# Silu on the Scalar engine for most expert slots, Tanh form kept in the attention softmax slots, and the softmax low half moved to GpSimd

A Trainium2 kernel in raw Bass, reviewed for correctness before it was run.

## The reference

~~~python
import numpy as np
import jax
import jax.numpy as jnp
def _softmax(x, axis=-1):
    return jax.nn.softmax(x, axis=axis)
def _gelu(x):
    return jax.nn.gelu(x, approximate=True)
def _silu(x):
    return jax.nn.silu(x)
def _sigmoid(x):
    return jax.nn.sigmoid(x)
def _layernorm(x, axis=-1, eps=1e-05):
    m = jnp.mean(x, axis=axis, keepdims=True)
    v = jnp.var(x, axis=axis, keepdims=True)
    return (x - m) / jnp.sqrt(v + eps)
def _scatter_add(tgt, idx, src, axis=0):
    return tgt.at[idx].add(src)
def _segment_sum(src, seg, n):
    return jax.ops.segment_sum(src, seg, n)
kernel_name = 'mk_macaron_d1_jaxref_r8_e97e4c'
def setup_inputs(seed: int=0):
    np.random.seed(seed)
    _w = jnp.asarray
    def _L0_attn_setup():
        import jax, jax.numpy as jnp
        import numpy as np
        EMB_DIM = 256
        NUM_HEADS = 16
        HEAD_DIM = EMB_DIM // NUM_HEADS
        B, T = (4, 256)
        key = jax.random.key(seed)
        ks = jax.random.split(key, 6)
        s = lambda fan_in: 1.0 / np.sqrt(fan_in)
        return {'x': jax.random.normal(ks[0], (B, T, EMB_DIM), dtype=jnp.float32), 'Wq': jax.random.normal(ks[1], (EMB_DIM, EMB_DIM), dtype=jnp.float32) * s(EMB_DIM), 'Wk': jax.random.normal(ks[2], (EMB_DIM, HEAD_DIM), dtype=jnp.float32) * s(EMB_DIM), 'Wv': jax.random.normal(ks[3], (EMB_DIM, HEAD_DIM), dtype=jnp.float32) * s(EMB_DIM), 'Wo': jax.random.normal(ks[4], (EMB_DIM, EMB_DIM), dtype=jnp.float32) * s(EMB_DIM), 'bo': jax.random.normal(ks[5], (EMB_DIM,), dtype=jnp.float32) * 0.01}
    _L0_attn_in = _L0_attn_setup()
    def _L0_ffn_setup():
        import jax, jax.numpy as jnp
        import numpy as np
        NUM_EXPERTS = 32
        TOP_K = 8
        SELECT_TOP_K = 4
        THRESHOLD = 0.5
        HIDDEN = 256
        D_FF = 96
        def _moe_forward(hidden_states, gate_weight, gate_up_proj, down_proj, similarity):
            B, S_len, H = hidden_states.shape
            E, K, Ssel = (NUM_EXPERTS, TOP_K, SELECT_TOP_K)
            x = hidden_states.reshape(-1, H)
            router_logits = x @ gate_weight.T
            router_probs = jax.nn.softmax(router_logits.astype(jnp.float32), axis=-1).astype(router_logits.dtype)
            router_top_value, router_indices = jax.lax.top_k(router_probs, K)
            routing_weights = router_top_value / jnp.clip(jnp.sum(router_top_value, axis=-1, keepdims=True), 1e-12, None)
            sim = similarity.astype(jnp.float32)
            sim = sim.at[jnp.arange(E), jnp.arange(E)].set(1.0)
            prim = router_indices[:, :Ssel]
            sec = router_indices[:, Ssel:]
            sim_cand = sim[sec[:, :, None], prim[:, None, :]]
            best_sim = jnp.max(sim_cand, axis=-1)
            best_i = jnp.argmax(sim_cand, axis=-1)
            prim_rep = jnp.broadcast_to(prim[:, None, :], sim_cand.shape)
            best_primary = jnp.take_along_axis(prim_rep, best_i[..., None], axis=-1)[..., 0]
            new_sec = jnp.where(best_sim < THRESHOLD, sec, best_primary) if THRESHOLD > 0.0 else best_primary
            rerouted_indices = jnp.concatenate([prim, new_sec], axis=1)
            combine = jnp.sum(jax.nn.one_hot(rerouted_indices, E, dtype=routing_weights.dtype) * routing_weights[..., None], axis=1)
            def expert_step(y, params):
                wgu, wd, cw = params
                gu = x @ wgu.T
                g, u = jnp.split(gu, 2, axis=-1)
                h = jax.nn.silu(g) * u
                y = y + h @ wd.T * cw[:, None]
                return (y, None)
            y0 = jnp.zeros_like(x)
            y, _ = jax.lax.scan(expert_step, y0, (gate_up_proj, down_proj, combine.T))
            return y.reshape(B, S_len, H)
        key = jax.random.key(seed)
        ks = jax.random.split(key, 5)
        hidden_states = jax.random.normal(ks[0], (4, 256, HIDDEN), dtype=jnp.float32)
        gate_weight = jax.random.normal(ks[1], (NUM_EXPERTS, HIDDEN), dtype=jnp.float32) * 0.02
        gate_up_proj = jax.random.normal(ks[2], (NUM_EXPERTS, 2 * D_FF, HIDDEN), dtype=jnp.float32) * 0.02
        down_proj = jax.random.normal(ks[3], (NUM_EXPERTS, HIDDEN, D_FF), dtype=jnp.float32) * 0.02
        similarity = jax.random.uniform(ks[4], (NUM_EXPERTS, NUM_EXPERTS), dtype=jnp.float32)
        return {'hidden_states': hidden_states, 'gate_weight': gate_weight, 'gate_up_proj': gate_up_proj, 'down_proj': down_proj, 'similarity': similarity}
    _L0_ffn_in = _L0_ffn_setup()
    _d = {'L0_attn_x': _L0_attn_in['x'], 'L0_attn_Wq': _L0_attn_in['Wq'], 'L0_attn_Wk': _L0_attn_in['Wk'], 'L0_attn_Wv': _L0_attn_in['Wv'], 'L0_attn_Wo': _L0_attn_in['Wo'], 'L0_attn_bo': _L0_attn_in['bo'], 'L0_ffn_gate_weight': _L0_ffn_in['gate_weight'], 'L0_ffn_gate_up_proj': _L0_ffn_in['gate_up_proj'], 'L0_ffn_down_proj': _L0_ffn_in['down_proj'], 'L0_ffn_similarity': _L0_ffn_in['similarity']}
    _x0 = _d['L0_attn_x']
    _d['L0_attn_x'] = jax.random.normal(jax.random.fold_in(jax.random.key(seed), 1), (4, 256, 256), dtype=_x0.dtype)
    del _x0
    return _d
def reference(L0_attn_x, L0_attn_Wq, L0_attn_Wk, L0_attn_Wv, L0_attn_Wo, L0_attn_bo, L0_ffn_gate_weight, L0_ffn_gate_up_proj, L0_ffn_down_proj, L0_ffn_similarity):
    def _L0_attn_ref(x, Wq, Wk, Wv, Wo, bo):
        import jax, jax.numpy as jnp
        import numpy as np
        EMB_DIM = 256
        NUM_HEADS = 16
        HEAD_DIM = EMB_DIM // NUM_HEADS
        B, T = (4, 256)
        Bsz, Tlen, C = x.shape
        H, D = (NUM_HEADS, HEAD_DIM)
        q = (x @ Wq).reshape(Bsz, Tlen, H, D)
        k = x @ Wk
        v = x @ Wv
        scores = jnp.einsum('bihd,bjd->bhij', q, k) / jnp.sqrt(jnp.float32(D))
        i = jnp.arange(Tlen)[:, None]
        j = jnp.arange(Tlen)[None, :]
        causal = j <= i
        scores = jnp.where(causal, scores, -jnp.inf)
        attn = jax.nn.softmax(scores, axis=-1)
        out = jnp.einsum('bhij,bjd->bihd', attn, v).reshape(Bsz, Tlen, C)
        return out @ Wo + bo
    def _L0_ffn_ref(hidden_states, gate_weight, gate_up_proj, down_proj, similarity):
        import jax, jax.numpy as jnp
        import numpy as np
        NUM_EXPERTS = 32
        TOP_K = 8
        SELECT_TOP_K = 4
        THRESHOLD = 0.5
        HIDDEN = 256
        D_FF = 96
        def _moe_forward(hidden_states, gate_weight, gate_up_proj, down_proj, similarity):
            B, S_len, H = hidden_states.shape
            E, K, Ssel = (NUM_EXPERTS, TOP_K, SELECT_TOP_K)
            x = hidden_states.reshape(-1, H)
            router_logits = x @ gate_weight.T
            router_probs = jax.nn.softmax(router_logits.astype(jnp.float32), axis=-1).astype(router_logits.dtype)
            router_top_value, router_indices = jax.lax.top_k(router_probs, K)
            routing_weights = router_top_value / jnp.clip(jnp.sum(router_top_value, axis=-1, keepdims=True), 1e-12, None)
            sim = similarity.astype(jnp.float32)
            sim = sim.at[jnp.arange(E), jnp.arange(E)].set(1.0)
            prim = router_indices[:, :Ssel]
            sec = router_indices[:, Ssel:]
            sim_cand = sim[sec[:, :, None], prim[:, None, :]]
            best_sim = jnp.max(sim_cand, axis=-1)
            best_i = jnp.argmax(sim_cand, axis=-1)
            prim_rep = jnp.broadcast_to(prim[:, None, :], sim_cand.shape)
            best_primary = jnp.take_along_axis(prim_rep, best_i[..., None], axis=-1)[..., 0]
            new_sec = jnp.where(best_sim < THRESHOLD, sec, best_primary) if THRESHOLD > 0.0 else best_primary
            rerouted_indices = jnp.concatenate([prim, new_sec], axis=1)
            combine = jnp.sum(jax.nn.one_hot(rerouted_indices, E, dtype=routing_weights.dtype) * routing_weights[..., None], axis=1)
            def expert_step(y, params):
                wgu, wd, cw = params
                gu = x @ wgu.T
                g, u = jnp.split(gu, 2, axis=-1)
                h = jax.nn.silu(g) * u
                y = y + h @ wd.T * cw[:, None]
                return (y, None)
            y0 = jnp.zeros_like(x)
            y, _ = jax.lax.scan(expert_step, y0, (gate_up_proj, down_proj, combine.T))
            return y.reshape(B, S_len, H)
        return _moe_forward(hidden_states, gate_weight, gate_up_proj, down_proj, similarity)
    x = L0_attn_x
    x = x + 0.5 * _L0_ffn_ref(_layernorm(x, axis=-1), L0_ffn_gate_weight, L0_ffn_gate_up_proj, L0_ffn_down_proj, L0_ffn_similarity)
    x = x + _L0_attn_ref(_layernorm(x, axis=-1), L0_attn_Wq, L0_attn_Wk, L0_attn_Wv, L0_attn_Wo, L0_attn_bo)
    x = x + 0.5 * _L0_ffn_ref(_layernorm(x, axis=-1), L0_ffn_gate_weight, L0_ffn_gate_up_proj, L0_ffn_down_proj, L0_ffn_similarity)
    return x
_drawn_inputs = setup_inputs
def setup_inputs(seed=0):
    import zlib
    import numpy as np
    out = dict(_drawn_inputs(seed))
    spreads = {}
    factors = {'L0_attn_bo': 5.537,
     'L0_ffn_gate_weight': 8.0,
     'L0_ffn_gate_up_proj': 8.0,
     'L0_ffn_down_proj': 8.0,
     'L0_ffn_similarity': 8.0}
    for name, (base, spread) in spreads.items():
        noise = np.random.default_rng([zlib.crc32(name.encode()), seed]).standard_normal(out[name].shape)
        drawn = base * np.exp(spread * noise) if base else spread * noise
        out[name] = jnp.asarray(drawn.astype(out[name].dtype))
    for name, factor in factors.items():
        out[name] = (out[name] * factor).astype(out[name].dtype)
    return out
~~~

## The kernel before

This version passed the check below.

Parts that the change does not touch are left out, as marked.

~~~python
import concourse.bass as bass
from concourse import mybir
from contextlib import ExitStack
P = 128
B, T, C = 4, 256, 256
NT = B * T // P
BT = T // P
KC = C // P
E, F = 32, 96
TOP, PRIM = 8, 4
SEC = TOP - PRIM
H, D = 16, 16
HB = P // D
EG = 4
G = E // EG
GC = EG * 2 * F
HC = GC // 2
FC = EG * F // P
RB = GC // P
STEPS = RB // 2 + FC
BIG = -1.0e30
EPS = 1e-5
HP = H // 2
HG = 4
VC = 3 * D + 1
SHIFT = 8.0
SMS = H // 4 + H // 2
MOVES = 3 * (H // HB)
PHASE = G * BT
ALL = 2 * B * PHASE
GU_BANKS = 3
JOBS_OF = {"GW": 1, "LNc": 1, "R1a": 1, "R1t": 1, "R2a": 1, "R2b0": 1, "R2b1": 1, "QK": 2, "SMT": 1,
           "OU1": 1, "OU2": 1, "PREP": 1} | {f"PS{w}": 2 for w in range(HP)} | {f"SM{m}": 1 for m in range(SMS)}
SPLIT = ("GW", "LNc", "QK", "PREP", "SMT")
PARTS = 4
LN = (("LNa", 0), ("LNb", 3), ("LNc", 6))
ROUTE = (("R1a", 9), ("R1t", 12), ("R1b", 15), ("R1c", 18), ("R2a", 21), ("R2b0", 24), ("R2b1", 25), ("R2c", 27), ("R2d", 30))
SM_AT, PS_AT = 22, 45
ATTEND = ((("QK", 10),) + tuple((f"SM{m}", SM_AT + m) for m in range(SMS)) + (("SMT", SM_AT + SMS),)
          + tuple((f"PS{w}", PS_AT + PARTS * w) for w in range(HP)) + tuple((f"PV{w}", PS_AT + PARTS * w + 3) for w in range(HP))
          + tuple((f"OUn{i}", PS_AT + PARTS * 2 * (i + 1)) for i in range(H // HG))
          + (("OU1", PS_AT + PARTS * HP + 2), ("OU2", PS_AT + PARTS * HP + 5)))
AGAIN = PS_AT + PARTS * HP + 8
FIRST_ROUTER = {1: 4, 2: 36, 3: 92}
PREP_PARTS = (0, 1, 3)
def make_schedule():
    before = [("LNa", 0), ("GW", 0), ("LNb", 0), ("LNc", 0), ("R1a", 0), ("PREP", 0), ("R1t", 0), ("PREP", 1),
              ("R1b", 0), ("R1c", 0), ("PREP", 2), ("R2a", 0), ("PREP", 3), ("R2b0", 0), ("R2b1", 0), ("PREP", 4), ("R2c", 0),
              ("PREP", 5), ("R2d", 0)]
    after = {}
    for b, start in FIRST_ROUTER.items():
        for name, off in LN + ROUTE:
            after.setdefault(start + off, []).append((name, b))
    for b in range(B):
        start = PARTS * (PHASE * (b + 1) + 2) - 1
        for name, off in LN:
            after.setdefault(start + off, []).append((name, B + b))
            after.setdefault(start + AGAIN + off, []).append((name, 2 * B + b))
        for name, off in ATTEND:
            after.setdefault(start + off, []).append((name, b))
        for name, off in ROUTE:
            after.setdefault(start + AGAIN + off, []).append((name, B + b))
    per_slot = len(PREP_PARTS)
    for m in range(STEPS * (G - 1)):
        after.setdefault(PARTS * (m // per_slot) + PREP_PARTS[m % per_slot], []).append(("PREP", STEPS + m))
    return before, after
BEFORE, AFTER = make_schedule()
PLAIN = (max(AFTER) // PARTS // BT + 1) * BT
ORDER = BEFORE + [step for part in sorted(AFTER) for step in AFTER[part]]
def buffer_users(names):
    users = [step for step in ORDER if step[0] in names]
    return dict(zip(users[1:], users))
WORK_BEFORE = buffer_users(("LNb", "LNc", "QK", "R2b0", "R2b1", "R2d", "OU1", "OU2"))
for partner, name in (("LNb", "LNc"), ("OU1", "OU2")):
    assert all(before[0] == partner for step, before in WORK_BEFORE.items() if step[0] == name)
for chain in (("LNa", "LNb", "LNc"), ("R1a", "R1t", "R1b", "R1c", "R2a", "R2b0", "R2b1", "R2c", "R2d")):
    assert all(before[0] == chain[chain.index(step[0]) - 1] for step, before in buffer_users(chain).items())
def number_jobs():
    job, copy, seq, jobs, copies, seen = {}, {}, {}, 0, 0, {}
    for step in ORDER:
        for i in range(JOBS_OF.get(step[0], 0)):
            job[step, i] = jobs
            jobs += 1
        if step[0] in SPLIT:
            copy[step] = copies
            copies += 1
        seq[step] = seen.get(step[0], 0)
        seen[step[0]] = seq[step] + 1
    return job, copy, seq
JOB, COPY, SEQ = number_jobs()
def phase_of(u):
    return u // PHASE % B, u % PHASE // BT, u % BT
def macaron(nc, x_in, wq, wk, wv, wo, bo, gate_w, gate_up, down, sim, out):
    f32, f32r, u32 = mybir.dt.float32, mybir.dt.float32r, mybir.dt.uint32
    bf16, f16 = mybir.dt.bfloat16, mybir.dt.float16
    ALU, ACT, AX = mybir.AluOpType, mybir.ActivationFunctionType, mybir.AxisListType.X
# ... lines 97 to 100 left out
    q_dram = nc.dram_tensor("q_dram", (B, 2, P, H // HB, T), f32, kind="Internal").ap()
    with ExitStack() as ctx:
        def sb(name, shape, dt, stack=ctx):
            return stack.enter_context(nc.sbuf_tensor(name, shape, dt))
        def sem(name):
            return ctx.enter_context(nc.semaphore(name))
# ... lines 107 to 120 left out
        qs = sb("qs", [P, H, T], f32r)
        probs = sb("probs", [P, 3 * T], f32)
        p_hi, p_lo = sb("p_hi", [P, 3 * T], f16), sb("p_lo", [P, 3 * T], f16)
        work = sb("work", [P, 2, 2 * T], f32)
        xn = work[:, 0, :].rearrange("p (i c) -> p i c", i=BT)
# ... lines 126 to 163 left out
        def bank(name):
            return ctx.enter_context(nc.psum_tensor(name, [P, 512], f32))
        gu_banks = [bank(f"gu{i}") for i in range(GU_BANKS)]
        tr_bank, dn_bank, pv_bank = bank("tr"), bank("dn"), bank("pv")
        job_banks = [bank("job0"), bank("job1")]
        gu_banks.append(job_banks[0])
        pv = pv_bank[:, 0:BT * HG * VC].rearrange("p (i h d) -> p i h d", i=BT, h=HG)
        x_loaded = [sem(f"x_loaded{b}") for b in range(B)]
        gate_loaded, sim_loaded = sem("gate_loaded"), sem("sim_loaded")
        raw_loaded, wo_loaded = sem("raw_loaded"), sem("wo_loaded")
        gu_loaded, d_loaded = sem("gu_loaded"), sem("d_loaded")
        q_out, q_moved, max_moved, out_stored = sem("q_out"), sem("q_moved"), sem("max_moved"), sem("out_stored")
        pool_chain, sim_cleared = sem("pool_chain"), sem("sim_cleared")
        ident_ready, consts_ready, attn_w_ready = sem("ident_ready"), sem("consts_ready"), sem("attn_w_ready")
        dve_chain = sem("dve_chain")
        job_filled = sem("job_filled")
        job_copied = sem("job_copied")
        job_drained = [sem("job_drained0"), sem("job_drained1")]
        var_ready, rstd_ready, xn_ready = sem("var_ready"), sem("rstd_ready"), sem("xn_ready")
        router_exp, onehot_ready, cw_ready = sem("router_exp"), sem("onehot_ready"), sem("cw_ready")
        p_hi_ready, p_ready, v_ready = sem("p_hi_ready"), sem("p_ready"), sem("v_ready")
        probs_used, pv_read = sem("probs_used"), sem("pv_read")
        gu_done, tanh_done = sem("gu_done"), sem("tanh_done")
        silu_done, h_ready = sem("silu_done"), sem("h_ready")
        tr_done, ht_hi_ready, ht_ready = sem("tr_done"), sem("ht_hi_ready"), sem("ht_ready")
        dn_done, x_added = sem("dn_done"), sem("x_added")
        block = ctx.enter_context(nc.Block())
        def base(b):
            return 64 * (b % 2)
        def filled(eng, step, i=0):
            eng.wait_ge(job_filled, JOB[step, i] + 1)
        def drained(eng, step, i=0):
            j = JOB[step, i]
            eng.wait_ge(job_drained[j % 2], j // 2 + 1)
        def job_bank(step, i=0):
            return job_banks[JOB[step, i] % 2][:, :]
        def drained_sem(step, i=0):
            return job_drained[JOB[step, i] % 2]
        def prep_parts(s, bank_):
            if s < RB // 2:
                return [(raw_gu[:, 2 * s + r, k * P:(k + 1) * P], bank_[:, (k * 2 + r) * P:(k * 2 + r + 1) * P])
                        for k in range(KC) for r in range(2)]
            j = s - RB // 2
            flat = raw_d[:, :, :, :].rearrange("p k e f -> p k (e f)")
            return [(flat[:, k, j * P:(j + 1) * P], bank_[:, k * P:(k + 1) * P]) for k in range(KC)]
# ... lines 209 to 214 left out
        def sm_chunk(m):
            return (0, 4 * m, 4, P) if m < H // 4 else (1, 2 * (m - H // 4), 2, T)
        def work_free(eng, me):
            prev = WORK_BEFORE.get(me)
# ... lines 219 to 227 left out
            elif name == "QK":
                eng.wait_ge(q_out, 32 * (n + 1))
        def walk(part, step, plain_group, last):
            def slot(u, loop):
                for q in range(PARTS):
                    part(q, u, *phase_of(u), loop)
                    for name, n in AFTER.get(PARTS * u + q, ()):
                        step(name, n)
            for name, n in BEFORE:
# ... lines 237 to 250 left out
        def _(sp):
# ... lines 252 to 270 left out
            for b in range(B):
# ... lines 272 to 274 left out
                if b >= 2:
                    sp.wait_ge(probs_used, HP * (b - 1))
                for m, part in enumerate((q_hi, q_lo)):
                    sp.dma_start(q_dram[b, m].rearrange("p a t -> p (a t)"), part.bitcast(f32)).then_inc(q_out, 16)
                sp.wait_ge(q_out, 32 * (b + 1))
                for row, m in ((0, 0), (D, 1), (2 * D, 0)):
# ... lines 281 to 284 left out
                for m, part in enumerate((neg_hi, neg_lo)):
                    row = base(b) + 3 * D + m
                    sp.dma_start(qs[row:row + 1, :, :].bitcast(f32), part.bitcast(f32)).then_inc(max_moved, 16)
            for t in range(NT):
                b, i = t // BT, t % BT
                sp.wait_ge(x_added, PHASE * (B + b + 1) - BT + i + 1)
                sp.dma_start(out_rows[:, t, :], x[:, t, :]).then_inc(out_stored, 16)
            sp.wait_ge(out_stored, 16 * NT)
        @block.gpsimd
        def _(pool):
            steps = [0]
            def link(ins):
                steps[0] += 1
                ins.then_inc(pool_chain, 1)
                pool.wait_ge(pool_chain, steps[0])
            def rsqrt(n):
                pool.wait_ge(var_ready, n + 1)
                nc.gpsimd.tensor_tensor(rstd[:], var_eps[:], minus_half[:], ALU.pow).then_inc(rstd_ready, 1)
            nc.gpsimd.memset(sim_bd[:], 0.0).then_inc(sim_cleared, 1)
            link(nc.gpsimd.memset(ident[:], 0.0))
            link(nc.gpsimd.memset(minus_half[:], -0.5))
            link(nc.gpsimd.affine_select(out=ident[:], in_=ident[:], compare_op=ALU.not_equal, fill=1.0,
                                         base=0, pattern=[[-1, P]], channel_multiplier=1))
            nc.gpsimd.tensor_copy(ident_b[:], ident[:]).then_inc(ident_ready, 1)
            link(nc.gpsimd.iota(iota[:], pattern=[[1, E]], base=0, channel_multiplier=0,
                                allow_small_or_imprecise_dtypes=True))
            for r in range(PRIM):
                link(nc.gpsimd.memset(rank[:, r:r + 1], float(PRIM - r)))
            link(nc.gpsimd.memset(ones_row, 1.0))
            rsqrt(0)
            pool.wait_ge(sim_loaded, 16 * SEC)
            nc.gpsimd.affine_select(out=sim_bd[:], in_=sim_bd[:], compare_op=ALU.not_equal, fill=1.0,
                                    base=0, pattern=[[-1, P]], channel_multiplier=1).then_inc(consts_ready, 1)
            link(nc.gpsimd.memset(hide_q[:], 0.0))
            link(nc.gpsimd.affine_select(out=hide_q[:], in_=hide_q[:], compare_op=ALU.is_ge, fill=BIG,
                                         base=0, pattern=[[1, P]], channel_multiplier=-1))
            link(nc.gpsimd.memset(hide_k[:], 0.0))
            link(nc.gpsimd.affine_select(out=hide_k[:], in_=hide_k[:], compare_op=ALU.is_ge, fill=BIG,
                                         base=0, pattern=[[-1, P]], channel_multiplier=1))
            link(nc.gpsimd.memset(v3[:, :, :, 3 * D:VC], 1.0))
            link(nc.gpsimd.memset(ks[32:64, :].bitcast(f32), 1.0))
            link(nc.gpsimd.memset(ks[96:128, :].bitcast(f32), 1.0))
            pool.wait_ge(raw_loaded, 16 * 3)
            link(nc.gpsimd.memset(wk_hi[:].bitcast(f32), 0.0))
            link(nc.gpsimd.memset(wk_lo[:].bitcast(f32), 0.0))
            raw = probs[:, 0:KC * C].rearrange("p (k n) -> p k n", k=KC)
            raw_kv = probs[:, KC * C:KC * (C + 2 * D)].rearrange("p (k n) -> p k n", k=KC)
            link(nc.gpsimd.tensor_copy(wq_hi[:], raw))
            link(nc.gpsimd.tensor_tensor(wq_lo[:], raw, wq_hi[:].bitcast(f32), ALU.subtract))
            link(nc.gpsimd.tensor_copy(wv_hi[:], raw_kv[:, :, D:2 * D]))
            link(nc.gpsimd.tensor_tensor(wv_lo[:], raw_kv[:, :, D:2 * D], wv_hi[:].bitcast(f32), ALU.subtract))
            for n in (0, 1, 2, 4, 5, 6):
                cols = slice(n * D, (n + 1) * D)
                link(nc.gpsimd.tensor_copy(wk_hi[:, :, cols], raw_kv[:, :, 0:D]))
                last = nc.gpsimd.tensor_tensor(wk_lo[:, :, cols], raw_kv[:, :, 0:D],
                                               wk_hi[:, :, cols].bitcast(f32), ALU.subtract)
                if n == 6:
                    last.then_inc(attn_w_ready, 1)
                else:
                    link(last)
            def split_v(n):
                drained(pool, ("QK", n), 1)
                if n >= 2:
                    pool.wait_ge(probs_used, HP * (n - 1))
                a, b, c = (v3[:, n % 2, :, m * D:(m + 1) * D] for m in range(3))
                link(nc.gpsimd.tensor_copy(a, v_raw[:]))
                link(nc.gpsimd.tensor_tensor(v_raw[:], v_raw[:], a, ALU.subtract))
                link(nc.gpsimd.tensor_copy(b, v_raw[:]))
                nc.gpsimd.tensor_tensor(c, v_raw[:], b, ALU.subtract).then_inc(v_ready, 1)
            for name, n in ORDER[1:]:
                if name == "LNa":
                    rsqrt(SEQ[name, n])
                elif name == "QK":
                    split_v(n)
        @block.scalar
        def _(act):
            def copy(out_, in_, scale=1.0):
                return nc.scalar.activation(out_, in_, ACT.Copy, scale=scale)
            act.dma_start(attn[0:E, 0, :], gate_w).then_inc(gate_loaded, 16)
            act.wait_ge(sim_cleared, 1)
            for n in range(SEC):
                act.dma_start(sim_bd[n * E:(n + 1) * E, n * E:(n + 1) * E], sim).then_inc(sim_loaded, 16)
            def step(name, n):
                me = (name, n)
                if name == "PREP":
                    filled(act, me)
                    o, i = prep_out(wgu_hi, wd_hi, n, job_bank(me))
                    copy(o, i).then_inc(job_copied, 1)
                elif name == "GW":
                    filled(act, me)
                    copy(gw_hi[:].rearrange("p k e -> p (k e)"), job_bank(me)[:, 0:KC * E]).then_inc(job_copied, 1)
                elif name == "LNc":
                    filled(act, me)
                    cols = slice(T * (n % B), T * (n % B + 1))
# ... lines 379 to 391 left out
                elif name == "QK":
                    filled(act, me, 0)
                    work_free(act, me)
                    copy(q_hi, job_bank(me, 0), scale=D ** -0.5).then_inc(job_copied, 1)
                elif name == "SMT":
                    filled(act, me)
                    if n >= 1:
                        act.wait_ge(max_moved, 32 * n)
                    nc.scalar.activation(neg_hi, job_bank(me)[0:H, 0:T], ACT.Copy, bias=SHIFT).then_inc(job_copied, 1)
                elif name[0:2] == "PS":
                    w = int(name[2:])
                    if n == 0 and w == 0:
                        act.wait_ge(attn_w_ready, 1)
                    for half, (lo, hi) in enumerate(((0, 2 * T), (2 * T, 3 * T))):
                        filled(act, me, half)
                        if half == 0 and HP * n + w >= 1:
                            act.wait_ge(p_ready, HP * n + w)
                        nc.scalar.activation(probs[:, lo:hi], job_bank(me, half)[:, 0:hi - lo], ACT.Exp)\
                            .then_inc(drained_sem(me, half), 1)
                    for half in range(2):
                        drained(act, me, half)
                    if HP * n + w >= 1:
                        act.wait_ge(probs_used, HP * n + w)
                    copy(p_hi[:], probs[:]).then_inc(p_hi_ready, 1)
                elif name == "OU1":
                    filled(act, me)
                    work_free(act, me)
                    copy(attn_t, job_bank(me).rearrange("p (i n) -> p i n", i=BT)).then_inc(drained_sem(me), 1)
            def gate(a, u, i, loop):
                act.wait_ge(gu_done, u * 2 + a + 1)
                if a == 0 and not (isinstance(u, int) and u < 2):
                    act.wait_ge(tr_done, u - 1)
                src = gu_banks[(2 * i + a) if loop else (2 * u + a) % GU_BANKS]
                gate_cols = src[:, 0:HC].rearrange("p (e n) -> p e n", e=2)[:, :, 0:F]
                nc.scalar.activation(h[:, i, 2 * a:2 * a + 2, :], gate_cols, ACT.Tanh, scale=0.5).then_inc(tanh_done, 1)
            def keep_hi(u, i):
                act.wait_ge(tr_done, u + 1)
                if not (isinstance(u, int) and u < 2):
                    act.wait_ge(dn_done, u - 1)
                copy(ht_hi[:, i, :], tr_bank[:, 0:FC * P]).then_inc(ht_hi_ready, 1)
            def part(q, u, b, g, i, loop):
                if q < 2:
                    gate(q, u, i, loop)
                elif q == 2 and not (isinstance(u, int) and u < 1):
                    keep_hi(u - 1, 1 - i)
            def plain_group(u0, b, g0):
                with act.Fori(g0, G) as g:
                    for i in range(BT):
                        for q in range(PARTS):
                            part(q, g * BT + (u0 + i), b, g, i, True)
            walk(part, step, plain_group, lambda: keep_hi(ALL - 1, 1))
        @block.vector
        def _(dve):
            steps = [0]
            V = nc.vector
            def link(ins):
# ... lines 448 to 451 left out
            def choose(n, b, oh, w8):
                link(V.tensor_reduce(best[:], cand[:], AX, ALU.max))
                link(V.tensor_tensor(pick[:], cand[:], best[:, :, :, None].to_broadcast(four), ALU.is_equal))
                link(V.tensor_tensor(pick[:], pick[:], rank[:, None, None, :].to_broadcast(four), ALU.mult))
                V.tensor_scalar(best[:], best[:], 0.5, None, ALU.is_ge)
                link(V.tensor_reduce(gain[:], pick[:], AX, ALU.max))
                V.tensor_tensor(moved[:], best[:], w8[:, :, PRIM:TOP], ALU.mult)
                link(V.tensor_tensor(pick[:], pick[:], gain[:, :, :, None].to_broadcast(four), ALU.is_equal))
                V.tensor_tensor(slot_w[:, :, PRIM:TOP], w8[:, :, PRIM:TOP], moved[:], ALU.subtract)
                link(V.tensor_tensor(pick[:], pick[:], moved[:, :, :, None].to_broadcast(four), ALU.mult))
                link(V.tensor_reduce(gain[:], pick[:].rearrange("p i j k -> p i k j"), AX, ALU.add))
                link(V.tensor_tensor(slot_w[:, :, 0:PRIM], w8[:, :, 0:PRIM], gain[:], ALU.add))
            def compare(me, i, oh):
                prod4 = prod.rearrange("p (j k e) -> p j k e", j=SEC, k=PRIM)
                rows = job_bank(me)[:, 0:P].rearrange("p (j e) -> p j e", j=SEC)
                V.tensor_tensor(prod4, rows[:, :, None, :].to_broadcast([P, SEC, PRIM, E]),
                                oh[:, i, None, 0:PRIM, :].to_broadcast([P, SEC, PRIM, E]), ALU.mult)\
                    .then_inc(drained_sem(me), 1)
                drained(dve, me)
                link(V.tensor_reduce(cand[:, i], prod4, AX, ALU.add))
            def step(name, n):
                me = (name, n)
                b, oh, w8 = n % B, onehot[:], top[:]
                if name == "PREP":
                    dve.wait_ge(job_copied, COPY[me] + 1)
                    o, i = prep_out(wgu_lo, wd_lo, n, job_bank(me))
                    o_hi, _ = prep_out(wgu_hi, wd_hi, n, job_bank(me))
                    V.tensor_tensor(o, i, o_hi.bitcast(f32), ALU.subtract).then_inc(drained_sem(me), 1)
                elif name == "GW":
                    dve.wait_ge(job_copied, COPY[me] + 1)
# ... lines 482 to 484 left out
                elif name == "LNa":
                    if n < B:
                        dve.wait_ge(x_loaded[b], 16)
                    elif n < 2 * B:
                        dve.wait_ge(x_added, PHASE * (b + 1))
                    else:
                        drained(dve, ("OU2", b))
# ... lines 492 to 496 left out
                    link(ins)
                    V.tensor_scalar(var_eps[:], mv[:, :, 1], EPS, None, ALU.add).then_inc(var_ready, 1)
                elif name == "LNb":
                    dve.wait_ge(rstd_ready, SEQ[me] + 1)
# ... lines 501 to 505 left out
                elif name == "LNc":
                    dve.wait_ge(job_copied, COPY[me] + 1)
                    cols = slice(T * b, T * (b + 1))
                    V.tensor_tensor(xt_lo[:, :, cols], job_bank(me).rearrange("p (k n) -> p k n", k=KC),
                                    xt_hi[:, :, cols].bitcast(f32), ALU.subtract).then_inc(drained_sem(me), 1)
                    drained(dve, me)
                elif name == "R1t":
# ... lines 513 to 517 left out
                elif name == "R1b":
                    dve.wait_ge(router_exp, n + 1)
                    link(V.tensor_reduce(total[:], pr[:], AX, ALU.add))
                    link(V.reciprocal(total[:], total[:]))
                    link(V.tensor_tensor(pr[:], pr[:], total[:, :, None].to_broadcast([P, BT, E]), ALU.mult))
                    for i in range(BT):
                        ins = V.max(w8[:, i, :], pr[:, i, :])
# ... lines 525 to 529 left out
                elif name == "R1c":
                    if n == 0:
                        dve.wait_ge(consts_ready, 1)
                    V.tensor_tensor(oh, top_f[:, :, :, None].to_broadcast([P, BT, TOP, E]),
                                    iota[:, None, None, :].to_broadcast([P, BT, TOP, E]), ALU.is_equal)\
                        .then_inc(onehot_ready, 1)
                    link(V.tensor_reduce(total[:], w8, AX, ALU.add))
                    link(V.tensor_scalar(total[:], total[:], 1e-12, None, ALU.max))
                    link(V.reciprocal(total[:], total[:]))
                    link(V.tensor_tensor(w8, w8, total[:, :, None].to_broadcast([P, BT, TOP]), ALU.mult))
                elif name[0:3] == "R2b":
                    filled(dve, me)
                    work_free(dve, me)
                    compare(me, int(name[3]), oh)
                elif name == "R2c":
                    choose(n, b, oh, w8)
                elif name == "R2d":
                    work_free(dve, me)
                    prod8 = prod.rearrange("p (i k e) -> p i k e", i=BT, k=TOP)
                    link(V.tensor_tensor(prod8, oh, slot_w[:, :, :, None].to_broadcast([P, BT, TOP, E]), ALU.mult))
                    V.tensor_reduce(cw[:, BT * b:BT * (b + 1), :], prod8.rearrange("p i k e -> p i e k"), AX, ALU.add)\
                        .then_inc(cw_ready, 1)
                    dve.wait_ge(cw_ready, n + 1)
                elif name == "QK":
                    dve.wait_ge(job_copied, COPY[me] + 1)
                    V.scalar_tensor_tensor(q_lo, job_bank(me, 0), D ** -0.5, q_hi.bitcast(f32),
                                           ALU.mult, ALU.subtract).then_inc(drained_sem(me, 0), 1)
                    filled(dve, me, 1)
                    if n == 0:
                        dve.wait_ge(attn_w_ready, 1)
                    if n >= 1:
                        dve.wait_ge(v_ready, n)
                    if n >= 2:
                        dve.wait_ge(probs_used, HP * (n - 1))
                    kv = job_bank(me, 1)
                    o = base(n)
                    link(V.tensor_copy(ks[o:o + 3 * D, :], kv[o:o + 3 * D, 0:T]))
                    low = slice(o + 2 * D, o + 3 * D)
                    V.tensor_tensor(ks[low, :], kv[low, 0:T], ks[low, :].bitcast(f32), ALU.subtract)
                    V.tensor_copy(v_raw[:], kv[:, T:T + BT * D].rearrange("p (i d) -> p i d", i=BT))\
                        .then_inc(drained_sem(me, 1), 1)
                elif name == "SMT":
                    dve.wait_ge(job_copied, COPY[me] + 1)
                    if n >= 1:
                        filled(dve, ("OU1", n - 1))
                    V.scalar_tensor_tensor(neg_lo, job_bank(me)[0:H, 0:T], SHIFT, neg_hi.bitcast(f32),
                                           ALU.add, ALU.subtract).then_inc(drained_sem(me), 1)
                elif name[0:2] == "PS":
                    dve.wait_ge(p_hi_ready, HP * n + int(name[2:]) + 1)
                    if HP * n + int(name[2:]) >= 1:
                        dve.wait_ge(probs_used, HP * n + int(name[2:]))
                    V.tensor_tensor(p_lo[:], probs[:], p_hi[:], ALU.subtract).then_inc(p_ready, 1)
                elif name[0:2] == "SM":
                    i, hh, heads, _ = sm_chunk(int(name[2:]))
                    filled(dve, me)
                    V.tensor_reduce(neg_max[:, i, hh:hh + heads], job_bank(me).rearrange("p (a n) -> p a n", a=heads),
                                    AX, ALU.max, negate=True).then_inc(drained_sem(me), 1)
                elif name[0:3] == "OUn":
                    g = int(name[3])
                    dve.wait_ge(probs_used, HP * n + (g + 1) * HG // 2)
                    if g == 0:
                        dve.wait_ge(max_moved, 32 * (n + 1))
                    V.tensor_reduce(summed[:].rearrange("p i h d -> p (i h) d"),
                                    pv[:, :, :, 0:3 * D].rearrange("p i h (m d) -> p (i h) d m", m=3), AX, ALU.add)
                    link(V.reciprocal(rsum[:], pv[:, :, :, 3 * D]))
                    V.tensor_tensor(attn[:, :, g * HG * D:(g + 1) * HG * D].rearrange("p i (h d) -> p i h d", h=HG),
                                    summed[:], rsum[:, :, :, None].to_broadcast([P, BT, HG, D]), ALU.mult)\
                        .then_inc(pv_read, 1)
                elif name == "OU2":
                    filled(dve, me)
                    tiles = slice(BT * n, BT * (n + 1))
                    V.tensor_tensor(x[:, tiles, :], job_bank(me).rearrange("p (i c) -> p i c", i=BT), x[:, tiles, :],
                                    ALU.add).then_inc(drained_sem(me), 1)
            def weigh(a, u, b, g, i, loop):
                if isinstance(u, int) and u % PHASE == 0 and a == 0:
                    dve.wait_ge(cw_ready, u // PHASE + 1)
                dve.wait_ge(tanh_done, u * 2 + a + 1)
                src = gu_banks[(2 * i + a) if loop else (2 * u + a) % GU_BANKS]
                gate_cols = src[:, 0:HC].rearrange("p (e n) -> p e n", e=2)[:, :, 0:F]
                both = h[:, i, 2 * a:2 * a + 2, :]
                V.scalar_tensor_tensor(both, both, 1.0, gate_cols, ALU.add, ALU.mult).then_inc(silu_done, 1)
                dve.wait_ge(silu_done, u * 2 + a + 1)
                for e in range(2 * a, 2 * a + 2):
                    up = src[:, (e % 2) * 2 * F + F:(e % 2 + 1) * 2 * F]
                    ins = V.scalar_tensor_tensor(h[:, i, e, :], h[:, i, e, :], cw[:, BT * b + i, bass.ds(g * EG + e, 1)],
                                                 up, ALU.mult, ALU.mult)
                ins.then_inc(h_ready, 1)
            def keep_lo(u, i):
                dve.wait_ge(ht_hi_ready, u + 1)
                if not (isinstance(u, int) and u < 2):
                    dve.wait_ge(dn_done, u - 1)
                V.tensor_tensor(ht_lo[:, i, :], tr_bank[:, 0:FC * P], ht_hi[:, i, :].bitcast(f32),
                                ALU.subtract).then_inc(ht_ready, 1)
            def add(u, t):
                dve.wait_ge(dn_done, u + 1)
                if not (isinstance(u, int) and u < 2):
                    dve.wait_ge(x_added, u - 1)
                V.scalar_tensor_tensor(x[:, t, :], dn_bank[:, 0:C], 0.25, x[:, t, :], ALU.mult, ALU.add).then_inc(x_added, 1)
            def part(q, u, b, g, i, loop):
                if q < 2:
                    weigh(q, u, b, g, i, loop)
                elif q == 2 and not (isinstance(u, int) and u < 1):
                    keep_lo(u - 1, 1 - i)
                elif q == 3 and not (isinstance(u, int) and u < 2):
                    b2 = phase_of(u - 2)[0] if isinstance(u, int) else b
                    add(u - 2, BT * b2 + i)
            def plain_group(u0, b, g0):
                with dve.Fori(g0, G) as g:
                    for i in range(BT):
                        for q in range(PARTS):
                            part(q, g * BT + (u0 + i), b, g, i, True)
            def last():
                keep_lo(ALL - 1, 1)
                add(ALL - 2, NT - 2)
                add(ALL - 1, NT - 1)
            walk(part, step, plain_group, last)
        @block.tensor
        def _(pe):
            def mm(out_, lhs, rhs, start, stop, **kw):
# ... lines 649 to 660 left out
            def step(name, n):
# ... lines 662 to 710 left out
                elif name[0:3] == "R2b":
                    dst = claim(me)
                    drained(pe, ("R2a", n))
                    mm(dst[:, 0:P], onehot_t[:, int(name[3]), :], sim_bd[:], True, True).then_inc(job_filled, 1)
                elif name == "QK":
                    dst = claim(me, 0)
# ... lines 717 to 789 left out
            def times_v(n, w):
                pe.wait_ge(p_ready, HP * n + w + 1)
                if w == 0:
                    pe.wait_ge(v_ready, n + 1)
                if 2 * w % HG == 0 and HP * n + w > 0:
                    pe.wait_ge(pv_read, (HP * n + w) * 2 // HG)
                v = [v3[:, n % 2, i, :] for i in range(BT)]
                for a in range(2):
                    hh = (2 * w + a) % HG
                    blocks = ((0, a * T, 0), (1, a * T + P, 0), (1, 2 * T + a * P, 1))
                    for i, at, keys in blocks:
                        mm(pv[:, i, hh, :], p_hi[:, at:at + P], v[keys], keys == 0, False)
                        ins = mm(pv[:, i, hh, :], p_lo[:, at:at + P], v[keys], False, i == keys)
                ins.then_inc(probs_used, 1)
            def gate_up_products(a, u, b, g, i, loop):
                if a == 0 and isinstance(u, int) and u % PHASE == 0:
# ... lines 806 to 811 left out
                if loop:
                    if isinstance(u, int) and u == PLAIN:
                        pe.wait_ge(h_ready, 2 * u)
                    pe.wait_ge(h_ready, u * 2 + (a - GU_BANKS))
                    dst = gu_banks[2 * i + a]
                else:
                    if 2 * u + a >= GU_BANKS:
                        pe.wait_ge(h_ready, 2 * u + a - GU_BANKS + 1)
                    dst = gu_banks[(2 * u + a) % GU_BANKS]
                ac = slice(a * HC, (a + 1) * HC)
                ins = split_product(dst[:, 0:HC], [p_ for k in range(KC) for p_ in
                                                   three(xt_hi[:, k, tok], xt_lo[:, k, tok], wgu_hi[:, g, k, ac], wgu_lo[:, g, k, ac])])
                ins.then_inc(gu_done, 1)
            def transpose_h(u, i):
                pe.wait_ge(h_ready, u * 2 + 2)
                if not (isinstance(u, int) and u < 1):
                    pe.wait_ge(ht_ready, u)
# ... lines 829 to 832 left out
            def down_products(u, g, i):
# ... lines 834 to 837 left out
                if not (isinstance(u, int) and u < 1):
                    pe.wait_ge(x_added, u)
                ins = split_product(dn_bank[:, 0:C], [p_ for j in range(FC) for p_ in
                                                      three(ht_hi[:, i, j * P:(j + 1) * P], ht_lo[:, i, j * P:(j + 1) * P],
                                                            wd_hi[:, g, j, :], wd_lo[:, g, j, :])])
                ins.then_inc(dn_done, 1)
            def part(q, u, b, g, i, loop):
                if q < 2:
                    gate_up_products(q, u, b, g, i, loop)
# ... lines 847 to 850 left out
            def plain_group(u0, b, g0):
                if u0 + g0 * BT == PLAIN:
                    pe.wait_ge(h_ready, 2 * PLAIN)
                with pe.Fori(g0, G) as g:
                    for i in range(BT):
# ... lines 856 to 862 left out
_INS = ["L0_attn_x", "L0_attn_Wq", "L0_attn_Wk", "L0_attn_Wv", "L0_attn_Wo", "L0_attn_bo",
        "L0_ffn_gate_weight", "L0_ffn_gate_up_proj", "L0_ffn_down_proj", "L0_ffn_similarity"]
def kernel(**inputs):
# ... lines 866 to 871 left out
    for name in _INS:
        a = _np.ascontiguousarray(inputs[name])
        arrays[f"in_{name}"] = a
        args.append(nc.dram_tensor(f"in_{name}", a.shape, _mybir.dt.from_np(a.dtype), kind="ExternalInput").ap())
    args.append(nc.dram_tensor("out_x", (B, T, C), _mybir.dt.float32, kind="ExternalOutput").ap())
# ... lines 877 to 880 left out
~~~

## The change

The change takes work off the Vector engine. In most FFN slots the Scalar engine now computes the gate with one Silu activation, so the Vector engine's `(tanh + 1) * gate` instruction and its self-wait go away, and the residual scale becomes 0.5. In slots that also run an attention softmax Exp (`TANH_SLOTS`) the Tanh form and its 0.25 scale stay, so that the activation table need not switch between Exp and Silu there. The subtraction that makes `p_lo` moves from the Vector engine to GpSimd, which walks the same `ORDER`.

~~~diff
--- before.py
+++ after.py
@@ -64,8 +64,9 @@
     for m in range(STEPS * (G - 1)):
         after.setdefault(PARTS * (m // per_slot) + PREP_PARTS[m % per_slot], []).append(("PREP", STEPS + m))
     return before, after
 BEFORE, AFTER = make_schedule()
+TANH_SLOTS = {part // PARTS for part in AFTER for name, _ in AFTER[part] if name[0:2] == "PS"}
 PLAIN = (max(AFTER) // PARTS // BT + 1) * BT
 ORDER = BEFORE + [step for part in sorted(AFTER) for step in AFTER[part]]
 def buffer_users(names):
     users = [step for step in ORDER if step[0] in names]
@@ -182,10 +183,10 @@
         var_ready, rstd_ready, xn_ready = sem("var_ready"), sem("rstd_ready"), sem("xn_ready")
         router_exp, onehot_ready, cw_ready = sem("router_exp"), sem("onehot_ready"), sem("cw_ready")
         p_hi_ready, p_ready, v_ready = sem("p_hi_ready"), sem("p_ready"), sem("v_ready")
         probs_used, pv_read = sem("probs_used"), sem("pv_read")
-        gu_done, tanh_done = sem("gu_done"), sem("tanh_done")
-        silu_done, h_ready = sem("silu_done"), sem("h_ready")
+        gu_done, gate_done = sem("gu_done"), sem("gate_done")
+        h_ready = sem("h_ready")
         tr_done, ht_hi_ready, ht_ready = sem("tr_done"), sem("ht_hi_ready"), sem("ht_ready")
         dn_done, x_added = sem("dn_done"), sem("x_added")
         block = ctx.enter_context(nc.Block())
         def base(b):
@@ -350,11 +351,18 @@
                 link(nc.gpsimd.tensor_copy(a, v_raw[:]))
                 link(nc.gpsimd.tensor_tensor(v_raw[:], v_raw[:], a, ALU.subtract))
                 link(nc.gpsimd.tensor_copy(b, v_raw[:]))
                 nc.gpsimd.tensor_tensor(c, v_raw[:], b, ALU.subtract).then_inc(v_ready, 1)
+            def rest_of_probs(m):
+                pool.wait_ge(p_hi_ready, m + 1)
+                if m >= 1:
+                    pool.wait_ge(probs_used, m)
+                nc.gpsimd.tensor_tensor(p_lo[:], probs[:], p_hi[:], ALU.subtract).then_inc(p_ready, 1)
             for name, n in ORDER[1:]:
                 if name == "LNa":
                     rsqrt(SEQ[name, n])
+                elif name[0:2] == "PS":
+                    rest_of_probs(HP * n + int(name[2:]))
                 elif name == "QK":
                     split_v(n)
         @block.scalar
         def _(act):
@@ -422,9 +430,12 @@
                 if a == 0 and not (isinstance(u, int) and u < 2):
                     act.wait_ge(tr_done, u - 1)
                 src = gu_banks[(2 * i + a) if loop else (2 * u + a) % GU_BANKS]
                 gate_cols = src[:, 0:HC].rearrange("p (e n) -> p e n", e=2)[:, :, 0:F]
-                nc.scalar.activation(h[:, i, 2 * a:2 * a + 2, :], gate_cols, ACT.Tanh, scale=0.5).then_inc(tanh_done, 1)
+                if isinstance(u, int) and u in TANH_SLOTS:
+                    nc.scalar.activation(h[:, i, 2 * a:2 * a + 2, :], gate_cols, ACT.Tanh, scale=0.5).then_inc(gate_done, 1)
+                else:
+                    nc.scalar.activation(h[:, i, 2 * a:2 * a + 2, :], gate_cols, ACT.Silu).then_inc(gate_done, 1)
             def keep_hi(u, i):
                 act.wait_ge(tr_done, u + 1)
                 if not (isinstance(u, int) and u < 2):
                     act.wait_ge(dn_done, u - 1)
@@ -573,13 +584,8 @@
                     if n >= 1:
                         filled(dve, ("OU1", n - 1))
                     V.scalar_tensor_tensor(neg_lo, job_bank(me)[0:H, 0:T], SHIFT, neg_hi.bitcast(f32),
                                            ALU.add, ALU.subtract).then_inc(drained_sem(me), 1)
-                elif name[0:2] == "PS":
-                    dve.wait_ge(p_hi_ready, HP * n + int(name[2:]) + 1)
-                    if HP * n + int(name[2:]) >= 1:
-                        dve.wait_ge(probs_used, HP * n + int(name[2:]))
-                    V.tensor_tensor(p_lo[:], probs[:], p_hi[:], ALU.subtract).then_inc(p_ready, 1)
                 elif name[0:2] == "SM":
                     i, hh, heads, _ = sm_chunk(int(name[2:]))
                     filled(dve, me)
                     V.tensor_reduce(neg_max[:, i, hh:hh + heads], job_bank(me).rearrange("p (a n) -> p a n", a=heads),
@@ -602,14 +608,14 @@
                                     ALU.add).then_inc(drained_sem(me), 1)
             def weigh(a, u, b, g, i, loop):
                 if isinstance(u, int) and u % PHASE == 0 and a == 0:
                     dve.wait_ge(cw_ready, u // PHASE + 1)
-                dve.wait_ge(tanh_done, u * 2 + a + 1)
+                dve.wait_ge(gate_done, u * 2 + a + 1)
                 src = gu_banks[(2 * i + a) if loop else (2 * u + a) % GU_BANKS]
-                gate_cols = src[:, 0:HC].rearrange("p (e n) -> p e n", e=2)[:, :, 0:F]
-                both = h[:, i, 2 * a:2 * a + 2, :]
-                V.scalar_tensor_tensor(both, both, 1.0, gate_cols, ALU.add, ALU.mult).then_inc(silu_done, 1)
-                dve.wait_ge(silu_done, u * 2 + a + 1)
+                if isinstance(u, int) and u in TANH_SLOTS:
+                    gate_cols = src[:, 0:HC].rearrange("p (e n) -> p e n", e=2)[:, :, 0:F]
+                    both = h[:, i, 2 * a:2 * a + 2, :]
+                    link(V.scalar_tensor_tensor(both, both, 1.0, gate_cols, ALU.add, ALU.mult))
                 for e in range(2 * a, 2 * a + 2):
                     up = src[:, (e % 2) * 2 * F + F:(e % 2 + 1) * 2 * F]
                     ins = V.scalar_tensor_tensor(h[:, i, e, :], h[:, i, e, :], cw[:, BT * b + i, bass.ds(g * EG + e, 1)],
                                                  up, ALU.mult, ALU.mult)
@@ -620,12 +626,13 @@
                     dve.wait_ge(dn_done, u - 1)
                 V.tensor_tensor(ht_lo[:, i, :], tr_bank[:, 0:FC * P], ht_hi[:, i, :].bitcast(f32),
                                 ALU.subtract).then_inc(ht_ready, 1)
             def add(u, t):
+                half = 0.25 if isinstance(u, int) and u in TANH_SLOTS else 0.5
                 dve.wait_ge(dn_done, u + 1)
                 if not (isinstance(u, int) and u < 2):
                     dve.wait_ge(x_added, u - 1)
-                V.scalar_tensor_tensor(x[:, t, :], dn_bank[:, 0:C], 0.25, x[:, t, :], ALU.mult, ALU.add).then_inc(x_added, 1)
+                V.scalar_tensor_tensor(x[:, t, :], dn_bank[:, 0:C], half, x[:, t, :], ALU.mult, ALU.add).then_inc(x_added, 1)
             def part(q, u, b, g, i, loop):
                 if q < 2:
                     weigh(q, u, b, g, i, loop)
                 elif q == 2 and not (isinstance(u, int) and u < 1):
~~~

## The check

The check is the build for the chip, then a run in the instruction-level simulator with its race detector on. The run must end, and the outputs must be finite and agree with the reference within bounds. The ways it can end:

A. it passes
B. a data race: two accesses to the same memory (SBUF, PSUM or DRAM) that nothing orders, a PSUM bank conflict among them
C. a semaphore race: a wait that different increments can meet, or an increment or clear that is not ordered with a wait and can change what the wait sees
D. deadlock or hang: instructions wait on each other for ever, whether the build finds the cycle, the simulator stops, or the run times out
E. NaN or inf turns up in an output or on the way
F. wrong values: finite, but they differ from the reference by more than the check allows
G. a read of memory that was never written or still holds another tile's data, or an access out of bounds
H. the build refuses the kernel: no space, an operand or instruction that the hardware rules do not allow, or a check of the builder such as low-precision accumulation
I. the chip stops the program with an error

## The review, before the run

**Slot set and scales.** A PS step sits at part 64b+71+45+4w, which is slot 16b+29+w. `TANH_SLOTS` is therefore 29–36, 45–52, 61–68 and 77–84. The last scheduled part is 263+85+30 = 378 (slot 94), so `PLAIN` = 96, and every tanh slot is unrolled with an integer `u`.

The Scalar `gate` and Vector `weigh` test the same `u`. `add` is called with `u - 2` and tests that argument, so the scale belongs to the slot whose `dn_bank` is being added. In the first looped slot `u - 2` is 94 or later, where 0.5 is right. `add(ALL - 2)` and `add(ALL - 1)` (slots 126 and 127) also take 0.5. Tanh gives h = 2·silu·up·cw and 0.25; Silu gives half of that and 0.5. The two agree.

**h.** ACT writes `h[:, i, 2a:2a+2]` after `act.wait_ge(tr_done, u - 1)`, so the transpose two slots back is done. DVE reads it after `gate_done >= 2u+a+1`, which has one increment per gate in either branch. In tanh slots `link(...)` orders the in-place product before the two readers. It counts statically and is never used inside `Fori`. PE reads after `h_ready`.

**gate/up banks.** PE overwrites a bank only after the matching `h_ready`. That follows DVE's wait on `gate_done`, so ACT's read is finished too.

**Lost self-wait.** `silu_done` also made DVE wait for its own earlier instructions, so other hazards might have leaned on it.
- LN and ROUTE chains: `BEFORE` runs them without any `weigh` between, so their own links suffice.
- `summed`, `rsum`, `attn` across OUn: PE waits `pv_read` before reusing `pv`, and the next OUn waits the following `probs_used`.
- `x`: `add` waits `x_added >= u - 1`, and both adds to one tile are two slots apart.
- `ht_lo`: `dn_done` implies PE saw `ht_ready`.
- `ks`, `v_raw`: QK waits `probs_used` and `v_ready` explicitly.
- `cw`: R2d waits on `cw_ready` itself.

**p_lo on GpSimd.** With m = 8n+w, Pool waits `p_hi_ready >= m+1`, so `probs` and `p_hi` are complete. It also waits `probs_used >= m`, so PE has read the old `p_lo`. ACT rewrites `probs` only after `p_ready >= m`, and `p_hi` after that and `probs_used >= m`. PE waits `p_ready >= m+1`, which covers both halves. Pool's early use of `probs` as weight staging is closed by `attn_w_ready`. All operands are SBUF. The f32 minus f16 form appears to be in use already in `split_v`, if `v3` is f16 like the probabilities it multiplies.

**Deadlock.** Pool follows `ORDER[1:]`, the order the other engines walk. PV(w) is three parts after PS(w) and one part before PS(w+1), so `probs_used >= m` never looks forward. `rsqrt` and `split_v` sit behind PS steps that need nothing later. PS indices rise monotonically over batches.

**Waits DVE dropped.** It no longer waits `p_hi_ready` or `probs_used` in PS. OUn and QK wait `probs_used` themselves, and job banks are released through `job_drained` by ACT.

**Build and numerics.** Shapes and access patterns of the activation are unchanged. The Trainium skill's "ScalarE: Activation LUTs" lists Silu among the functions, and Copy is in every table set. Gate values have a spread of about 2.6, so nothing overflows. The second router makes discrete choices, so a coarse Silu could flip a top-8 pick. The hi/lo products otherwise keep the precision they had.

The place that deserves least trust is `ACT.Silu` itself: its support in the tools and its accuracy cannot be read from this code. Next is the self-wait that went away.

Chances: A 80%, B 4%, C 1%, D 3%, E 1%, F 5%, G 1%, H 4%, I 1%.

Forecast: A

## The result

The version passed the check.

## Why

The change rests on four things: both engines and the add must agree on the form of each slot, nothing may have leaned on the removed self-wait, `p_lo` must stay ordered, and GpSimd must not block.

**One form per slot.** PS(n, w) has the schedule key 64n + 116 + 4w, which is slot 16n + 29 + w. `TANH_SLOTS` is therefore 29–36, 45–52, 61–68 and 77–84, all below `PLAIN` = 96. Those slots are unrolled, so `isinstance(u, int) and u in TANH_SLOTS` decides the same way in `gate` and `weigh`.

Tanh leaves (tanh(g/2) + 1)·g, which is 2·silu(g), and takes 0.25. Silu leaves silu(g) and takes 0.5. The add runs two slots late, as `add(u - 2, BT * b2 + i)`, and `half` tests that shifted argument.

Had it tested the caller's slot, slots 27 and 28 would have got 0.25 on a Silu result, half of what is due. Slots 35 and 36 would have got 0.5 on a Tanh result, twice what is due.

**The removed wait.** In Silu slots no Vector instruction writes `h` before the two multiplies read it. The writer is the Scalar engine, and `dve.wait_ge(gate_done, u * 2 + a + 1)` orders it. Both branches of `gate` increment `gate_done` once, so the looped counts hold too.

In Tanh slots the in-place product is wrapped in `link(...)`. Without that, the multiplies would read `h` unordered after a write on the same engine. The `link` counter is a Python number and would go wrong inside `Fori`, but Tanh slots never reach the loop.

The same `gate_done` wait keeps the Vector engine out of a gate/up bank while the Scalar engine reads it.

**p_lo.** With m = 8n + w, GpSimd waits for `p_hi_ready` ≥ m + 1, which gives finished inputs, and for `probs_used` ≥ m, which means that PE has read the old `p_lo`. The Scalar engine rewrites `probs` only after `p_ready` ≥ m. PE reads after `p_ready` ≥ m + 1. GpSimd is now the only engine that raises `p_ready`. Leaving the old Vector branch in place would have counted every step twice.

**No cycle.** GpSimd takes its work in `ORDER`, so a PS step can stand behind an `rsqrt` or a `split_v`. The attention LNa of batch b has key 64b + 71, between PS4 (64b + 68) and PS5 (64b + 72) of batch b − 1. That `rsqrt` waits for `var_ready`, which the Vector engine raises after its own add of slot 16b + 15 in that same part. Nothing in the printed code there needs PS5.

QK of batch b has key 64b + 81, one after PS7 of batch b − 1. PS7 needs `probs_used` from PV6 at 64b + 79, so it looks backward only.

**Not settled.** The result is one pass. It gives no error margin, so whether any router choice changed under Silu, or how near one came, is unknown. It gives no timing either. The dtypes of `h` and `v3` and most of the body of `walk` lie in left-out lines. A run with one of these guards removed was not run.

## On a chip

The page "ScalarE: Activation LUTs" describes activations as piecewise cubics fitted to per-function error budgets, and its table gives no budget for Silu; how close the chip's Silu is to the simulator's, and whether a router choice would change, is open. The same page prices a switch of table set at about 2.7 µs and does not name the set that holds Silu, so the cost of moving between Silu and the Exp/Tanh slots is open as well. Neither was measured in what is shown.

## The review in hindsight

The forecast was right. The deciding steps were counting the Tanh slots against `PLAIN`, noticing that "`add` is called with `u - 2` and tests that argument", and listing what might have leaned on `silu_done` instead of stopping at `h`.

One argument was thinner than it looked. On deadlock the review wrote that "`rsqrt` and `split_v` sit behind PS steps that need nothing later". That is one direction only. The move also puts PS steps behind `rsqrt` and `split_v`: PS5 of one batch waits on GpSimd for the `rsqrt` of the next batch's attention LNa, which waits for the Vector engine. The schedule keys (64b + 68, 71, 72), taken with the Vector engine's add of slot 16b + 15 in that part, show no wait that looks forward to PS5; the review named the shared order of the engines but did not work this case.

The numerical doubt about Silu was fairly placed and could not be closed by reading. The mixed f32/f16 subtraction on GpSimd was left conditional on a dtype in left-out lines, which was the honest form; the build accepted it.

## What to carry to other kernels

When an operation has two forms with different scale factors, check that every later stage picks its factor by the slot whose data it holds, above all where that stage runs some slots late.
When a same-engine wait is removed, look for a remaining write-then-read on that engine: the Trainium skill's page "VectorE: DVE Perf Modes" says that program order alone does not make one safe.
When work moves to another engine's in-order queue, check both directions: what now waits behind the moved work, and what the moved work now waits behind.
